# A change to a kernel

A Trainium2 kernel in raw Bass. Each change is traced through the code before it is run; then its result is given, and at the end why.

## The inputs

The reference program's inputs, by name, type and shape:

~~~text
x: float32 [16, 128, 128]
ctx_1024: float32 [16, 128, 128]
L0_xattn_Wq: float32 [128, 128]
L0_xattn_bq: float32 [128]
L0_xattn_Wk: float32 [128, 128]
L0_xattn_bk: float32 [128]
L0_xattn_Wv: float32 [128, 128]
L0_xattn_bv: float32 [128]
L0_xattn_Wo: float32 [128, 128]
L0_xattn_bo: float32 [128]
L0_ffn_Wqkv: float32 [6, 128, 3072]
L0_ffn_q_scale: float32 [6, 64]
L0_ffn_k_scale: float32 [6, 64]
L0_ffn_Wo: float32 [6, 1024, 128]
L0_ffn_ln_g: float32 [6, 128]
L0_ffn_ln_b: float32 [6, 128]
L0_ffn_W1: float32 [6, 128, 682]
L0_ffn_b1: float32 [6, 682]
L0_ffn_W2: float32 [6, 341, 128]
L0_ffn_b2: float32 [6, 128]
L1_xattn_Wq_c: float32 [128, 128]
L1_xattn_bq_c: float32 [128]
L1_xattn_Wk_s: float32 [128, 128]
L1_xattn_bk_s: float32 [128]
L1_xattn_Wv_s: float32 [128, 128]
L1_xattn_bv_s: float32 [128]
L1_xattn_Wq_s: float32 [128, 128]
L1_xattn_bq_s: float32 [128]
L1_xattn_Wk_c: float32 [128, 128]
L1_xattn_bk_c: float32 [128]
L1_xattn_Wv_c: float32 [128, 128]
L1_xattn_bv_c: float32 [128]
L1_xattn_Wg: float32 [128, 256]
L1_xattn_bg: float32 [128]
L1_ffn_wqkv: float32 [2, 128, 1536]
L1_ffn_q_scale: float32 [2, 64]
L1_ffn_k_scale: float32 [2, 64]
L1_ffn_wo: float32 [2, 512, 128]
L1_ffn_ln_g: float32 [2, 128]
L1_ffn_ln_b: float32 [2, 128]
L1_ffn_w1: float32 [2, 128, 682]
L1_ffn_b1: float32 [2, 682]
L1_ffn_w2: float32 [2, 341, 128]
L1_ffn_b2: float32 [2, 128]
~~~

## The kernel

This version passes the check below. Parts that the changes do not touch are left out, as marked.

~~~python
from contextlib import ExitStack
import numpy as np
import concourse.bass as bass
from concourse import mybir
ALU = mybir.AluOpType
ACT = mybir.ActivationFunctionType
F32 = mybir.dt.float32
I32 = mybir.dt.int32
BF16 = mybir.dt.bfloat16
AX = mybir.AxisListType
P = 128
NB = 16
# ... lines 13 to 47 left out
def build(nc, A, out):
# ... lines 49 to 56 left out
    with ExitStack() as ctx:
        sb = lambda name, shape, dt=F32: ctx.enter_context(nc.sbuf_tensor(name, shape, dt))
        sem = lambda name: ctx.enter_context(nc.semaphore(name))
        bank = [ctx.enter_context(nc.psum_tensor(f"bank{i}", [P, BLK], F32)) for i in range(8)]
# ... lines 61 to 149 left out
        ln_rsqrt = sem("ln_rsqrt")
# ... lines 151 to 250 left out
        def g_broadcast(pe, n, k, o):
            pe.wait_ge(ln_rsqrt, (n + 3) * RSQ)
            pe_broadcast(k, o)
# ... lines 254 to 262 left out
        def g_normalise(dve, n, k, o):
            dve.wait_ge(LN["bc"], NBLK + n + 1)
            nc.vector.tensor_tensor(group(z, k), g_cen[n % 2], bank[o][:], ALU.mult).then_inc(LN["xn"], 1)
# ... lines 266 to 463 left out
        def _(pe):
# ... lines 465 to 526 left out
            def x_step(s):
# ... lines 528 to 538 left out
                if s == 8:
                    pe.wait_ge(X0["res"], s - 2)
                    g_broadcast(pe, 0, 0, 7)
# ... lines 542 to 565 left out
            def pe_phase(ph):
# ... lines 567 to 714 left out
                def group_norm(s, slot_):
# ... lines 716 to 722 left out
                    if s % 2 == 0 and slot_ == 0:
                        normal_free(s)
                        g_broadcast(pe, n, n, 2)
# ... lines 726 to 743 left out
                def group_norm_1(s, slot_):
# ... lines 745 to 751 left out
                    if slot_ == 3:
                        g_broadcast(pe, n, n - 8, 2)
# ... lines 754 to 771 left out
                def step_0(s):
# ... lines 773 to 830 left out
                    if s == hi + 1:
                        for k in range(2):
                            g_broadcast(pe, 4 + k, k, k)
# ... lines 834 to 1041 left out
                                          start=True, stop=True)
                mm.then_inc(FF["var"], 1)
            def half_broadcast(h, o):
                pe.wait_ge(FF["rstd"], RSQ * (32 + h))
                for j in range(2):
                    mm = nc.tensor.transpose(bank4[o][:, j, :], fy[3][:, 2 * h + j:2 * h + j + 1].to_broadcast([P, P]), ident[:])
                mm.then_inc(FF["bc"], 1)
            def half_in(h, part, c, o):
                at_, w = CH[c]
                pe.wait_ge(FF["aff"], 32 + h)
                off = HID * (1 - part) + at_
                nc.tensor.matmul(bank[o][0:w, 0:256], w1[1][:, off:off + w], half(fxn, h), start=True, stop=True).then_inc(FF["up"], 1)
            def half_down(h, o):
                for c in range(3):
                    w = CH[c][1]
                    pe.wait_ge(FF["hid"], 3 * (31 + h) + c + 1)
                    mm = nc.tensor.matmul(bank[o][:, 0:256], w2[1][0:w, c, :], half(hid[c], h)[0:w, :], start=c == 0, stop=c == 2)
                mm.then_inc(FF["y"], 1)
            def full_in(part, c, o):
                at_, w = CH[c]
                pe.wait_ge(FF["aff"], 31)
                off = HID * (1 - part) + at_
                nc.tensor.matmul(bank[o][0:w, :], w1[1][:, off:off + w], fxn, start=True, stop=True).then_inc(FF["up"], 1)
            def full_down(o):
                for c in range(3):
                    w = CH[c][1]
                    pe.wait_ge(FF["hid"], 3 * 30 + c + 1)
                    mm = nc.tensor.matmul(bank[o][:], w2[1][0:w, c, :], hid[c][0:w, :], start=c == 0, stop=c == 2)
                mm.then_inc(FF["y"], 1)
            def tail(project_out):
                full_in(0, 1, 3)
                full_in(0, 2, 4)
                pe.wait_ge(AT["oe"][1], 112)
                project_out(111, (0,), 0)
                pe.wait_ge(in_act, NBLK + 2)
                half_mean(0, 1)
                pe.wait_ge(AT["res"][0], nth(0, 111))
                project_out(111, (1,), 1)
                full_in(1, 0, 5)
                full_in(1, 1, 6)
                pe.wait_ge(FF["ge"], 3 * 30 + 1)
                full_in(1, 2, 2)
                half_var(0, 1)
                pe.wait_ge(AT["res"][1], nth(1, 111))
                half_mean(1, 7)
                half_broadcast(0, 1)
                full_down(3)
                half_in(0, 0, 0, 1)
                half_in(0, 0, 1, 4)
                half_in(0, 0, 2, 0)
                half_var(1, 7)
                half_in(0, 1, 0, 5)
                half_in(0, 1, 1, 6)
                half_in(0, 1, 2, 2)
                half_broadcast(1, 7)
                turn_back(2, 3)
                half_down(0, 1)
                half_in(1, 0, 0, 7)
                half_in(1, 0, 1, 4)
                half_in(1, 0, 2, 0)
                half_in(1, 1, 0, 5)
                half_in(1, 1, 1, 6)
                half_in(1, 1, 2, 2)
                half_back(0, 1)
                pe.wait_ge(in_act, NBLK + 3)
                half_down(1, 3)
                half_back(1, 7)
            t0, ff0 = pe_phase(PHASES[0])
            t1, project_out = pe_phase(PHASES[1])
            def between(s, part):
                if (s, part) == (1, 1):
                    ff0(99, 0)
                    ff0(99, 1)
                if (s, part) == (1, 2):
                    ff0(99, 2)
                if (s, part) == (2, 1):
                    ff0(100, 0)
                    pe.wait_ge(FF["outer"], 3)
                    g_mean(pe, 6, 2, 6)
                if (s, part) == (2, 2):
# ... lines 1122 to 1128 stand in the diff
                if s == 4:
                    ff0(102, part)
                if (s, part) == (5, 0):
                    ff0(103, 1)
                if (s, part) == (5, 1):
                    pe.wait_ge(FF["outer"], 4)
                    g_mean(pe, 7, 3, 2)
                if (s, part) == (5, 2):
                    g_var(pe, 7, 3, 2)
                if (s, part) == (6, 1):
                    g_broadcast(pe, 7, 3, 2)
                if s in (7, 9):
                    n = 8 + (s - 7) // 2
                    if part == 0:
                        pe.wait_ge(LN["xn"], NBLK + n)
                        pe.wait_ge(YP["gt"], 8 * (n - 7))
# ... lines 1145 to 1157 stand in the diff
                    y_gate(fourth)
                between(s, 1)
                if third >= 0:
                    y_probs(third)
                if second >= 0:
                    y_values_in(second)
                if new >= 0:
                    y_first_projections(new)
                if third >= 0:
                    y_outputs(third)
                between(s, 2)
            turn_tokens(0)
            turn_tokens(1)
            pe.wait_ge(c_pool, 1)
            first_mean(0, 4)
            pe.wait_ge(ld_xw, 8 * 16)
            x_keys(0, 5)
            x_values_in(0, 6)
            first_mean(1, 7)
            pe_var(pe, 0, 1, 4)
            turn_tokens(2)
            pe.wait_ge(XP["dve"], K_READY[0])
            x_keys(1, 5)
            pe.wait_ge(XP["act"], V_READY[0])
            x_values_in(1, 6)
            turn_tokens(3)
            first_broadcast(0, 4)
            first_mean(2, 0)
            first_mean(3, 2)
            pe.wait_ge(in_act, 3)
            x_queries(0, 1)
            pe_var(pe, 1, 4, 7)
            x_step(0)
            pe.wait_ge(LN["xn"], 1)
            first_broadcast(1, 4)
            pe.wait_ge(XP["dve"], K_READY[1])
            first_broadcast(2, 5)
            pe.wait_ge(XP["act"], V_READY[1])
            first_broadcast(3, 6)
            x_queries(1, 7)
            pe.wait_ge(LN["xn"], 2)
            x_keys(2, 4)
            pe.wait_ge(LN["xn"], 3)
            x_values_in(2, 5)
            pe.wait_ge(LN["xn"], 4)
            x_queries(2, 6)
            pe.wait_ge(XP["dve"], K_READY[2])
            pe.wait_ge(XP["act"], V_READY[2])
            x_step(1)
            pe.wait_ge(XP["act"], Q_READY[1])
            x_keys(3, 7)
            pe.wait_ge(XP["act"], Q_READY[2])
            x_values_in(3, 6)
            pe.wait_ge(XP["dve"], K_READY[3])
            x_queries(3, 7)
            pe.wait_ge(XP["act"], Q_READY[3])
            nc.tensor.matmul(bank[7][:, 256:257], xwo[:], xbv[:], start=True, stop=True).then_inc(X0["y"], 1)
            for s in range(2, NB + 1):
                x_step(s)
            pe.wait_ge(XP["act"], MASKS_READY)
            for s in range(98):
                t0(s)
            y_step(0)
            t0(98)
            for s in range(1, 10):
                y_step(s)
            t1(96)
            y_step(10)
            y_step(11)
            for s in range(97, 112 + 2):
                t1(s)
                if s >= 112:
                    turn_back(s - 112, s - 112)
            tail(project_out)
        @block.scalar
        def _(act):
            col = lambda a: a.rearrange("(p o) -> p o", o=1)
            for i, n in enumerate(("Wq", "Wk", "Wv")):
                act.dma_start(xw[:, i, :], A["L0_xattn_" + n]).then_inc(ld_xw, 16)
            for i, n in enumerate(("bq", "bk", "bo")):
# ... lines 1238 to 1717 left out
        def _(dve):
# ... lines 1719 to 1746 left out
            def x_step(s):
# ... lines 1748 to 1756 left out
                if s == 8:
                    g_normalise(dve, 0, 0, 7)
# ... lines 1759 to 1777 left out
            def dve_phase(ph):
# ... lines 1779 to 1910 left out
                def group_norm(s, slot_):
# ... lines 1912 to 1916 left out
                    if s % 2 == 0 and slot_ == 0:
                        g_normalise(dve, n, n, 2)
# ... lines 1919 to 1936 left out
                def group_norm_1(s, slot_):
# ... lines 1938 to 1942 left out
                    if slot_ == 3:
                        g_normalise(dve, n, n - 8, 2)
# ... lines 1945 to 1962 left out
                def step_0(s):
# ... lines 1964 to 1990 left out
                    if s == hi + 1:
                        for k in range(2):
                            g_normalise(dve, 4 + k, k, k)
# ... lines 1994 to 2150 left out
            def half_hidden(h, c, o):
                w, f = CH[c][1], 31 + h
                dve.wait_ge(FF["up"], 6 * f + c + 4)
                dve.wait_ge(FF["gelu"], 3 * f + c + 1)
                dve.wait_ge(FF["y"], 31)
                nc.vector.scalar_tensor_tensor(out=half(hid[c], h)[0:w, :], in0=bank[o][0:w, 0:256], scalar=b1[1][0:w, c:c + 1],
                                               in1=half(gl[c], h)[0:w, :], op0=ALU.add, op1=ALU.mult).then_inc(FF["hid"], 1)
            def full_hidden(c, o):
                w = CH[c][1]
                dve.wait_ge(FF["up"], 6 * 30 + c + 4)
                dve.wait_ge(FF["gelu"], 3 * 30 + c + 1)
                nc.vector.scalar_tensor_tensor(out=hid[c][0:w, :], in0=bank[o][0:w, :], scalar=b1[1][0:w, c:c + 1],
                                               in1=gl[c][0:w, :], op0=ALU.add, op1=ALU.mult).then_inc(FF["hid"], 1)
            def full_close(o):
                dve.wait_ge(FF["y"], 31)
                x = group(z, 2)
                nc.vector.scalar_tensor_tensor(out=x, in0=bank[o][:], scalar=lnp[1][:, 2:3], in1=x, op0=ALU.add, op1=ALU.add
                                               ).then_inc(FF["z"], 1)
            def half_close(h, o):
                dve.wait_ge(FF["y"], 32 + h)
                x = half(group(z, 3), h)
                nc.vector.scalar_tensor_tensor(out=x, in0=bank[o][:, 0:256], scalar=lnp[1][:, 2:3], in1=x, op0=ALU.add, op1=ALU.add
                                               ).then_inc(FF["z"], 1)
            def half_outer(h):
                dve.wait_ge(FF["z"], 32 + h)
                x = half(group(base_x, 3), h)
                nc.vector.tensor_tensor(x, x, half(group(z, 3), h), ALU.add).then_inc(FF["outer"], 1)
            def tail(residual):
                residual(0, 111)
                half_centre(0, 1)
                residual(1, 111)
                for c, o in ((0, 5), (1, 6), (2, 2)):
                    full_hidden(c, o)
                half_newton(0, 1)
                half_centre(1, 7)
                half_normalise(0, 1)
                full_close(3)
                outer(PHASES[1], 2)
                half_newton(1, 7)
                for c, o in ((0, 5), (1, 6), (2, 2)):
                    half_hidden(0, c, o)
                half_normalise(1, 7)
                half_close(0, 1)
                half_outer(0)
                for c, o in ((0, 5), (1, 6), (2, 2)):
                    half_hidden(1, c, o)
                half_close(1, 3)
                half_outer(1)
            def between(s, part):
                if (s, part) == (1, 1):
                    ff0(99, 0)
                    ff0(99, 1)
                    outer(PHASES[0], 2)
                if (s, part) == (1, 2):
                    ff0(99, 2)
                if (s, part) == (2, 1):
                    ff0(100, 0)
                    g_centre(dve, 6, 2, 6)
                if (s, part) == (2, 2):
                    g_newton(dve, 6, 2, 6)
                    ff0(100, 2)
                if (s, part) == (3, 0):
                    g_normalise(dve, 6, 2, 6)
                    ff0(101, 0)
                if (s, part) == (3, 1):
                    ff0(101, 1)
                if s == 4:
                    ff0(102, part)
                if (s, part) == (5, 0):
                    ff0(103, 1)
                    outer(PHASES[0], 3)
                if (s, part) == (5, 1):
                    g_centre(dve, 7, 3, 2)
                if (s, part) == (5, 2):
                    g_newton(dve, 7, 3, 2)
                if (s, part) == (6, 1):
                    g_normalise(dve, 7, 3, 2)
                if s in (7, 9):
                    n = 8 + (s - 7) // 2
                    if part == 0:
# ... lines 2231 to 2238 stand in the diff
                if second >= 0:
                    y_row_max(second)
                if new >= 0:
                    y_project(new, 0)
                if second >= 0:
                    y_subtract(second)
                if fourth >= 0:
                    y_gate(fourth, 0)
                between(s, 1)
                if new >= 0:
                    y_project(new, 1)
                if fourth >= 0:
                    y_gate(fourth, 1)
                if second >= 0:
                    y_row_sum(second)
                if fourth >= 0:
                    y_gate(fourth, 2)
                if second >= 0:
                    y_inverse(second)
                if fourth >= 0:
                    y_gate(fourth, 3)
                between(s, 2)
            for s in range(98):
                t0(s)
            y_step(0)
            t0(98)
            for s in range(1, 10):
                y_step(s)
            t1(96)
            y_step(10)
            y_step(11)
            for s in range(97, 112 + 2):
                t1(s)
                if s in (111, 113):
                    outer(PHASES[1], (s - 111) // 2)
            tail(residual)
_INS = ["x", "ctx_1024"] + ["L0_xattn_" + n for n in "Wq bq Wk bk Wv bv Wo bo".split()] \
    + ["L0_ffn_" + n for n in "Wqkv q_scale k_scale Wo ln_g ln_b W1 b1 W2 b2".split()] \
    + ["L1_xattn_" + n for n in "Wq_c bq_c Wk_s bk_s Wv_s bv_s Wq_s bq_s Wk_c bk_c Wv_c bv_c Wg bg".split()] \
    + ["L1_ffn_" + n for n in "wqkv q_scale k_scale wo ln_g ln_b w1 b1 w2 b2".split()]
def kernel(**inputs):
    import concourse.bacc as _bacc
    from concourse.bass_utils import run_bass_kernel_spmd as _run
    nc = _bacc.Bacc("TRN2", target_bir_lowering=False, num_devices=1)
    arrays, aps = {}, {}
    for name in _INS:
        a = np.ascontiguousarray(inputs[name])
        arrays[f"in_{name}_dram"] = a
        aps[name] = nc.dram_tensor(f"in_{name}_dram", a.shape, mybir.dt.from_np(a.dtype), kind="ExternalInput").ap()
    out = nc.dram_tensor("out_0_dram", (NB, P, P), F32, kind="ExternalOutput").ap()
    build(nc, aps, out)
    r = _run(nc, [arrays], core_ids=[0])
    return r.results[0]["out_0_dram"]
~~~

## The check

Each version is built for the chip and then run in the instruction-level simulator with its race detector on. The run must end, and the outputs must be finite and agree with the reference within bounds. A version can fail by a data race, a semaphore race, a deadlock, NaN or inf, wrong values, a read of memory that it has not written, or a refusal by the build. The simulator fills memory that was never written with NaN and refuses most reads of bytes that still belong to an earlier tile.

## Change 1, to the kernel above

~~~diff
--- before.py
+++ after.py
@@ -1122,7 +1122,6 @@
                     g_var(pe, 6, 2, 6)
                     ff0(100, 2)
                 if (s, part) == (3, 0):
-                    g_broadcast(pe, 6, 2, 6)
                     ff0(101, 0)
                 if (s, part) == (3, 1):
                     ff0(101, 1)
@@ -1145,13 +1144,16 @@
                         g_mean(pe, n, n - 8, 2)
                     if part == 1:
                         g_var(pe, n, n - 8, 2)
-                    if part == 2:
-                        g_broadcast(pe, n, n - 8, 2)
+                if (s, part) in ((8, 0), (9, 2)):
+                    n = s
+                    g_broadcast(pe, n, n - 8, 2)
             def y_step(s):
                 new, second, third, fourth = (y_pair(s - d) for d in range(4))
                 between(s, 0)
                 if new >= 0:
                     y_second_projections(new)
+                if s == 3:
+                    g_broadcast(pe, 6, 2, 6)
                 if second >= 0:
                     y_scores(second)
                 if fourth >= 0:
@@ -2231,8 +2233,9 @@
                         g_centre(dve, n, n - 8, 2)
                     if part == 1:
                         g_newton(dve, n, n - 8, 2)
-                    if part == 2:
-                        g_normalise(dve, n, n - 8, 2)
+                if (s, part) in ((8, 0), (9, 2)):
+                    n = s
+                    g_normalise(dve, n, n - 8, 2)
             def y_step(s):
                 new, second, third, fourth = (y_pair(s - d) for d in range(4))
                 between(s, 0)
~~~

### Trace

1. The diff, hunk by hunk.
   - PE `between`, part (3, 0): `g_broadcast(pe, 6, 2, 6)` goes; it touches bank 6, `ln_rsqrt` and, through `pe_broadcast`, the `LN["bc"]` count.
   - PE `between`, s in (7, 9): the part 2 broadcast becomes a test on (8, 0) and (9, 2) with `n = s`, bank 2.
   - PE `y_step`: at `s == 3` the broadcast (6, 2, 6) is issued after `y_second_projections(new)`.
   - DVE `between`: the part 2 `g_normalise` becomes the same test on (8, 0) and (9, 2).

2. Groups 8 and 9 on PE. Formerly s = 7, part 2 gave n = 8 + 0 = 8, k = 0; s = 9 gave n = 8 + 1 = 9, k = 1. Now (8, 0) gives n = 8, k = 0 and (9, 2) gives n = 9, k = 1. The arguments agree.

3. Does the move from (7, 2) to (8, 0) cross an instruction? `between(s, 2)` is the last call of `y_step`. The loop `for s in range(1, 10): y_step(s)` goes straight to `y_step(8)`, which computes pair indices and calls `between(8, 0)`. The printed branches hold nothing else for (7, 2) or (8, 0). The PE stream is unchanged there. (9, 2) stays ahead of `t1(96)`.

4. The same on DVE: step 7 ends in `between(s, 2)` and step 8 opens with `between(s, 0)`. Normalise 8 keeps its neighbours. Could `n = s` fire in other steps? The tuple admits two pairs only, so each group is broadcast and normalised once.

5. Group 6, wait values. `pe.wait_ge(ln_rsqrt, (n + 3) * RSQ)` asks for 9 * RSQ, as before. `dve.wait_ge(LN["bc"], NBLK + n + 1)` asks for NBLK + 7. Broadcast 6 still precedes broadcast 7, issued at (6, 1), and follows broadcast 5 from `step_0`. The counts still name the same group.

6. Group 6, order on PE. Old: broadcast 6, `ff0(101, 0)`, `y_second_projections(3)`, `y_scores`. New: `ff0(101, 0)`, `y_second_projections(3)`, broadcast 6, `y_scores`. DVE is untouched: `g_normalise(dve, 6, 2, 6)`, then `ff0(101, 0)`, then `y_row_max`, `y_project(new, 0)`.

7. Can a cycle form? DVE now stands at normalise 6 until PE has passed two further routines. A deadlock needs one of them to wait for a DVE increment that comes with or after normalise 6, or for another engine's increment that depends on one. DVE work ahead of it, `g_newton(dve, 6, 2, 6)` and `ff0(100, 2)`, does not depend on broadcast 6. The first `y_project(3, 0)` and the DVE `ff0(101, 0)` come after it. A projection that feeds `y_project` need not wait for it, but a bank wait could; the bodies of `ff0` and `y_second_projections` are left out, so no such wait is shown.

8. Is bank 6 safe? Mean and variance sit in bank 6 from (2, 1) and (2, 2), and newton 6 is queued before normalise 6. The broadcast waits for the rsqrt count, which follows the variance's use. If either crossed routine wrote bank 6, the old code would need a wait on normalise 6 there, and the new order would hang; if neither does, nothing that the broadcast moves past shares the bank. The later `y_scores` keeps its place after the broadcast. The Trainium skill's PSUM page says that two engines on one bank and quadrant collide; here normalise reads only after its `LN["bc"]` wait.

9. Does the broadcast's source stay intact? `pe_broadcast(k, o)` takes k = 2, the same statistic as before; group 7 uses k = 3, and its mean comes only at (5, 1). No printed line overwrites group 6's statistics in between.

10. Is anything left out at s = 3? The call is unconditional on `new`, and `y_step(3)` runs once in `range(1, 10)`. The broadcast cannot be lost.

11. Weighing. The 8 and 9 hunks leave the instruction streams as they were. The one real move is broadcast 6 past `ff0(101, 0)` and `y_second_projections(3)`. Its riskiest access is the write of bank 6 with DVE held at normalise 6; `dve.wait_ge(LN["bc"], NBLK + n + 1)` orders the read. A hidden bank wait that makes a cycle is the remaining danger, and no printed line establishes one. The forecast is a pass, with deadlock as the main alternative.

Verdict before the run: it passes the check (chance of passing: 64 in 100).

### Result

The version passed the check. It also gave the right result on a Trainium2 chip.

## Why change 1 passed

A near version failed with a data race:

~~~text
PsumBankConflict: PSUM bank conflict (core 0): PE WRITE(bank2) and the earlier DVE READ(bank2) both use PSUM bank 2, partitions 0-31, and nothing orders them: the earlier instruction is DVE instruction #4137 and engine PE is only synchronized with DVE instructions through #4134.
Prior Instruction I-49426 : DVE TensorScalarPtr wait:S[ln_var]>=12 out=[dt.float32@lt_s_set+4:[[16, 128], [1, 4]]] in=[dt.float32@bank2_set:[[512, 128], [2, 4]], 0.00001] op0=AluOpType.add reverse0=False op1=AluOpType.bypass reverse1=False apply_transpose=False is_tensor_scalar_addr=False is_scalar_tensor_tensor=False is_tensor_tensor_scan=False negate_second_output=False  update:S[ln_rsqrt]++1
[cut]
~~~

From that version to this one:

~~~diff
--- before.py
+++ after.py
@@ -1146,5 +1146,5 @@
                         g_var(pe, n, n - 8, 2)
                 if (s, part) in ((8, 0), (9, 2)):
-                    n = 8 + (s - 8) // 2
+                    n = s
                     g_broadcast(pe, n, n - 8, 2)
             def y_step(s):
@@ -2235,5 +2235,5 @@
                         g_newton(dve, n, n - 8, 2)
                 if (s, part) in ((8, 0), (9, 2)):
-                    n = 8 + (s - 8) // 2
+                    n = s
                     g_normalise(dve, n, n - 8, 2)
             def y_step(s):
~~~

The rule is in the code. `pe.wait_ge(ln_rsqrt, (n + 3) * RSQ)` is the printed wait on `ln_rsqrt` ahead of the broadcast, and bank 2 is still being read by the newton chain, so `n` must name the group whose variance is in the bank. At (9, 2), `n = s` gives 9 and a wait for 12 * RSQ, with k = 1.

The near version's `n = 8 + (s - 8) // 2` gives 8 + 0 = 8 at s = 9, so PE waits for 11 * RSQ only, which group 8 already met. At (8, 0) both forms give 8.

The message fits this. The earlier DVE instruction waits `ln_var` >= 12, which is 9 + 3, reads bank2 and updates `ln_rsqrt`. PE is synchronised through #4134, short of #4137. The PE instruction is not named; it is likely the broadcast's write in bank 2 at (9, 2).

The PSUM page of the Trainium skill says a TensorE write and a VectorE read in one bank and quadrant at once raise an error and give wrong data. No run of the near version on a chip is shown.

The move of broadcast 6 is the other open place. Its wait, 9 * RSQ, and its bank travel with the call; the pass shows that no cycle forms.

The trace in hindsight. The forecast was right. Step 2 decided it: (9, 2) gives n = 9, k = 1, which recounts correctly. It was not carried into the wait of 12 * RSQ, the line that protects bank 2 from group 9's newton reads; step 11 ranked bank 6 as the riskiest access instead.

Step 6 writes "`y_second_projections(3)`" and step 7 "`y_project(3, 0)`"; both calls take `new`, which is `y_pair(3)`, and `y_pair` is left out, so the 3 is a guess.

The doubt of steps 7 and 8, a hidden bank wait in `ff0` or `y_second_projections`, rested on left-out bodies. The pass settles that no deadlock arises from the move.

To carry over. When a change rewrites how a group index is derived from a step number, evaluate it at every step that fires and carry the value into the semaphore threshold, not only into the buffer index. Here an index one too low made a wait already satisfied and left a PSUM bank unguarded.
